# Indirect scatters and accumulates without bounds checks: discarded rows sent to scratch rows in enlarged DRAM tensors

A Trainium2 kernel in raw Bass, reviewed for correctness before it was run.

## The reference

~~~python
import numpy as np
import jax
import jax.numpy as jnp
def _softmax(x, axis=-1):
    return jax.nn.softmax(x, axis=axis)
def _gelu(x):
    return jax.nn.gelu(x, approximate=True)
def _silu(x):
    return jax.nn.silu(x)
def _sigmoid(x):
    return jax.nn.sigmoid(x)
def _layernorm(x, axis=-1, eps=1e-05):
    m = jnp.mean(x, axis=axis, keepdims=True)
    v = jnp.var(x, axis=axis, keepdims=True)
    return (x - m) / jnp.sqrt(v + eps)
def _scatter_add(tgt, idx, src, axis=0):
    return tgt.at[idx].add(src)
def _segment_sum(src, seg, n):
    return jax.ops.segment_sum(src, seg, n)
kernel_name = 'mk_recurrent_d1_jaxref_r4_e20291'
def setup_inputs(seed: int=0):
    np.random.seed(seed)
    _w = jnp.asarray
    def _L0_attn_setup():
        import jax, jax.numpy as jnp
        import numpy as np
        from jax import lax
        B, S, E, SD = (8, 1024, 256, 8)
        def _reference_tuple_inner(x, W_in, b_in, W_g, b_g, W_out, b_out):
            embed_dim = W_in.shape[0]
            combined = jnp.einsum('bse,ec->bsc', x, W_in) + b_in
            embed = combined[..., :embed_dim]
            state_in = combined[..., embed_dim:]
            gate = jax.nn.sigmoid(jnp.einsum('bsc,cd->bsd', combined, W_g) + b_g)
            def step(state, gs):
                g, si = gs
                new = g * state + (1.0 - g) * si
                return (new, new)
            state0 = jnp.zeros((x.shape[0], state_in.shape[-1]), dtype=x.dtype)
            g_t = jnp.moveaxis(gate, 1, 0)
            si_t = jnp.moveaxis(state_in, 1, 0)
            final_state, states = lax.scan(step, state0, (g_t, si_t))
            states = jnp.moveaxis(states, 0, 1)
            out = jnp.einsum('bsc,cd->bsd', jnp.concatenate([embed, states], axis=-1), W_out) + b_out
            return (out, final_state)
        key = jax.random.key(seed)
        ks = jax.random.split(key, 4)
        x = jax.random.normal(ks[0], (B, S, E), dtype=jnp.float32)
        W_in = jax.random.normal(ks[1], (E, E + SD), dtype=jnp.float32) / np.sqrt(E)
        b_in = jnp.zeros((E + SD,), dtype=jnp.float32)
        W_g = jax.random.normal(ks[2], (E + SD, SD), dtype=jnp.float32) / np.sqrt(E + SD)
        b_g = jnp.zeros((SD,), dtype=jnp.float32)
        W_out = jax.random.normal(ks[3], (E + SD, E), dtype=jnp.float32) / np.sqrt(E + SD)
        b_out = jnp.zeros((E,), dtype=jnp.float32)
        return {'x': x, 'W_in': W_in, 'b_in': b_in, 'W_g': W_g, 'b_g': b_g, 'W_out': W_out, 'b_out': b_out}
    _L0_attn_in = _L0_attn_setup()
    def _L0_ffn_setup():
        import jax, jax.numpy as jnp
        import numpy as np
        DIM = 256
        INTER = 256
        E = 32
        K = 4
        G = 8
        LG = 4
        ROUTE_SCALE = 1.0
        CAP_FACTOR = 1.25
        B, S = (4, 512)
        def _gate(xf, wg):
            logits = xf @ wg.T
            scores = jax.nn.softmax(logits, axis=-1)
            sg = scores.reshape(-1, G, E // G)
            group_scores = sg.max(axis=-1)
            _, gtop = jax.lax.top_k(group_scores, LG)
            keep_g = jnp.sum(jax.nn.one_hot(gtop, G, dtype=jnp.float32), axis=1) > 0
            masked = jnp.where(keep_g[:, :, None], sg, -jnp.inf).reshape(-1, E)
            _, idx = jax.lax.top_k(masked, K)
            w = jnp.take_along_axis(scores, idx, axis=1)
            w = w / (w.sum(-1, keepdims=True) + 1e-09) * ROUTE_SCALE
            return (w.astype(xf.dtype), idx)
        def _forward(x, wg, w1, w2, w3, sw1, sw2, sw3):
            shape = x.shape
            xf = x.reshape(-1, DIM)
            N = xf.shape[0]
            cap = max(1, int(CAP_FACTOR * N * K / E))
            w, idx = _gate(xf, wg)
            fe = idx.reshape(-1)
            oh = jax.nn.one_hot(fe, E, dtype=jnp.int32)
            pos = (jnp.cumsum(oh, axis=0) * oh).sum(-1) - 1
            keep = pos < cap
            dest = jnp.where(keep, fe * cap + pos, E * cap)
            tok = jnp.arange(N * K, dtype=jnp.int32) // K
            buf_tok = jnp.full((E * cap + 1,), N, jnp.int32).at[dest].set(tok)[:-1]
            buf_w = jnp.zeros((E * cap + 1,), x.dtype).at[dest].set(w.reshape(-1))[:-1]
            xp = jnp.concatenate([xf, jnp.zeros((1, DIM), x.dtype)], axis=0)
            xe = xp[buf_tok].reshape(E, cap, DIM)
            h = jax.nn.silu(jnp.einsum('ecd,edh->ech', xe, w1)) * jnp.einsum('ecd,edh->ech', xe, w3)
            out = jnp.einsum('ech,ehd->ecd', h, w2) * buf_w.reshape(E, cap, 1)
            y = jnp.zeros((N + 1, DIM), x.dtype).at[buf_tok].add(out.reshape(E * cap, DIM))[:N]
            z = jax.nn.silu(xf @ sw1) * (xf @ sw3) @ sw2
            return (y + z).reshape(shape)
        key = jax.random.key(seed)
        ks = jax.random.split(key, 9)
        sd = DIM ** (-0.5)
        si = INTER ** (-0.5)
        x = jax.random.normal(ks[0], (B, S, DIM), jnp.float32)
        wg = jax.random.normal(ks[1], (E, DIM), jnp.float32) * sd
        w1 = jax.random.normal(ks[2], (E, DIM, INTER), jnp.float32) * sd
        w3 = jax.random.normal(ks[3], (E, DIM, INTER), jnp.float32) * sd
        w2 = jax.random.normal(ks[4], (E, INTER, DIM), jnp.float32) * si
        sw1 = jax.random.normal(ks[5], (DIM, INTER), jnp.float32) * sd
        sw3 = jax.random.normal(ks[6], (DIM, INTER), jnp.float32) * sd
        sw2 = jax.random.normal(ks[7], (INTER, DIM), jnp.float32) * si
        return dict(x=x, wg=wg, w1=w1, w2=w2, w3=w3, sw1=sw1, sw2=sw2, sw3=sw3)
    _L0_ffn_in = _L0_ffn_setup()
    _d = {'L0_attn_x': _L0_attn_in['x'], 'L0_attn_W_in': _L0_attn_in['W_in'], 'L0_attn_b_in': _L0_attn_in['b_in'], 'L0_attn_W_g': _L0_attn_in['W_g'], 'L0_attn_b_g': _L0_attn_in['b_g'], 'L0_attn_W_out': _L0_attn_in['W_out'], 'L0_attn_b_out': _L0_attn_in['b_out'], 'L0_ffn_wg': _L0_ffn_in['wg'], 'L0_ffn_w1': _L0_ffn_in['w1'], 'L0_ffn_w2': _L0_ffn_in['w2'], 'L0_ffn_w3': _L0_ffn_in['w3'], 'L0_ffn_sw1': _L0_ffn_in['sw1'], 'L0_ffn_sw2': _L0_ffn_in['sw2'], 'L0_ffn_sw3': _L0_ffn_in['sw3']}
    _x0 = _d['L0_attn_x']
    _d['L0_attn_x'] = jax.random.normal(jax.random.fold_in(jax.random.key(seed), 1), (4, 2048, 256), dtype=_x0.dtype)
    del _x0
    return _d
def reference(L0_attn_x, L0_attn_W_in, L0_attn_b_in, L0_attn_W_g, L0_attn_b_g, L0_attn_W_out, L0_attn_b_out, L0_ffn_wg, L0_ffn_w1, L0_ffn_w2, L0_ffn_w3, L0_ffn_sw1, L0_ffn_sw2, L0_ffn_sw3):
    def _L0_attn_ref(x, W_in, b_in, W_g, b_g, W_out, b_out):
        import jax, jax.numpy as jnp
        import numpy as np
        from jax import lax
        B, S, E, SD = (8, 1024, 256, 8)
        def _reference_tuple_inner(x, W_in, b_in, W_g, b_g, W_out, b_out):
            embed_dim = W_in.shape[0]
            combined = jnp.einsum('bse,ec->bsc', x, W_in) + b_in
            embed = combined[..., :embed_dim]
            state_in = combined[..., embed_dim:]
            gate = jax.nn.sigmoid(jnp.einsum('bsc,cd->bsd', combined, W_g) + b_g)
            def step(state, gs):
                g, si = gs
                new = g * state + (1.0 - g) * si
                return (new, new)
            state0 = jnp.zeros((x.shape[0], state_in.shape[-1]), dtype=x.dtype)
            g_t = jnp.moveaxis(gate, 1, 0)
            si_t = jnp.moveaxis(state_in, 1, 0)
            final_state, states = lax.scan(step, state0, (g_t, si_t))
            states = jnp.moveaxis(states, 0, 1)
            out = jnp.einsum('bsc,cd->bsd', jnp.concatenate([embed, states], axis=-1), W_out) + b_out
            return (out, final_state)
        return _reference_tuple_inner(x, W_in, b_in, W_g, b_g, W_out, b_out)[0]
    def _L0_ffn_ref(x, wg, w1, w2, w3, sw1, sw2, sw3):
        import jax, jax.numpy as jnp
        import numpy as np
        DIM = 256
        INTER = 256
        E = 32
        K = 4
        G = 8
        LG = 4
        ROUTE_SCALE = 1.0
        CAP_FACTOR = 1.25
        B, S = (4, 512)
        def _gate(xf, wg):
            logits = xf @ wg.T
            scores = jax.nn.softmax(logits, axis=-1)
            sg = scores.reshape(-1, G, E // G)
            group_scores = sg.max(axis=-1)
            _, gtop = jax.lax.top_k(group_scores, LG)
            keep_g = jnp.sum(jax.nn.one_hot(gtop, G, dtype=jnp.float32), axis=1) > 0
            masked = jnp.where(keep_g[:, :, None], sg, -jnp.inf).reshape(-1, E)
            _, idx = jax.lax.top_k(masked, K)
            w = jnp.take_along_axis(scores, idx, axis=1)
            w = w / (w.sum(-1, keepdims=True) + 1e-09) * ROUTE_SCALE
            return (w.astype(xf.dtype), idx)
        def _forward(x, wg, w1, w2, w3, sw1, sw2, sw3):
            shape = x.shape
            xf = x.reshape(-1, DIM)
            N = xf.shape[0]
            cap = max(1, int(CAP_FACTOR * N * K / E))
            w, idx = _gate(xf, wg)
            fe = idx.reshape(-1)
            oh = jax.nn.one_hot(fe, E, dtype=jnp.int32)
            pos = (jnp.cumsum(oh, axis=0) * oh).sum(-1) - 1
            keep = pos < cap
            dest = jnp.where(keep, fe * cap + pos, E * cap)
            tok = jnp.arange(N * K, dtype=jnp.int32) // K
            buf_tok = jnp.full((E * cap + 1,), N, jnp.int32).at[dest].set(tok)[:-1]
            buf_w = jnp.zeros((E * cap + 1,), x.dtype).at[dest].set(w.reshape(-1))[:-1]
            xp = jnp.concatenate([xf, jnp.zeros((1, DIM), x.dtype)], axis=0)
            xe = xp[buf_tok].reshape(E, cap, DIM)
            h = jax.nn.silu(jnp.einsum('ecd,edh->ech', xe, w1)) * jnp.einsum('ecd,edh->ech', xe, w3)
            out = jnp.einsum('ech,ehd->ecd', h, w2) * buf_w.reshape(E, cap, 1)
            y = jnp.zeros((N + 1, DIM), x.dtype).at[buf_tok].add(out.reshape(E * cap, DIM))[:N]
            z = jax.nn.silu(xf @ sw1) * (xf @ sw3) @ sw2
            return (y + z).reshape(shape)
        return _forward(x, wg, w1, w2, w3, sw1, sw2, sw3)
    x = L0_attn_x
    xn = _layernorm(x, axis=-1)
    s = _L0_attn_ref(xn, L0_attn_W_in, L0_attn_b_in, L0_attn_W_g, L0_attn_b_g, L0_attn_W_out, L0_attn_b_out)
    g = _silu(_L0_ffn_ref(xn, L0_ffn_wg, L0_ffn_w1, L0_ffn_w2, L0_ffn_w3, L0_ffn_sw1, L0_ffn_sw2, L0_ffn_sw3))
    x = x + s * g
    return x
_drawn_inputs = setup_inputs
def setup_inputs(seed=0):
    import zlib
    import numpy as np
    out = dict(_drawn_inputs(seed))
    spreads = {'L0_attn_b_in': (0.0, 0.1), 'L0_attn_b_g': (0.0, 0.8), 'L0_attn_b_out': (0.0, 0.1)}
    factors = {'L0_attn_W_g': 3.169}
    for name, (base, spread) in spreads.items():
        noise = np.random.default_rng([zlib.crc32(name.encode()), seed]).standard_normal(out[name].shape)
        drawn = base * np.exp(spread * noise) if base else spread * noise
        out[name] = jnp.asarray(drawn.astype(out[name].dtype))
    for name, factor in factors.items():
        out[name] = (out[name] * factor).astype(out[name].dtype)
    return out
~~~

## The kernel before

This version passed the check below.

Parts that the change does not touch are left out, as marked.

~~~python
import concourse.bass as bass
from concourse import mybir
from contextlib import ExitStack
F32 = mybir.dt.float32
F32R = mybir.dt.float32r
BF16 = mybir.dt.bfloat16
I32 = mybir.dt.int32
U32 = mybir.dt.uint32
ALU = mybir.AluOpType
ACT = mybir.ActivationFunctionType
X = mybir.AxisListType.X
P = 128
D = 256
KD = D // P
B, S = 4, 2048
N = B * S
TILES = N // P
GT = 4
GN = GT * P
GROUPS = N // GN
SD = 8
E = 32
EG = 8
KEEP_GROUPS = 4
K = 4
CAP = int(1.25 * N * K / E)
PAIR = 2 * P
PAIRS = CAP // PAIR - 1
STRIDE = CAP + PAIR
LOGIT_ROW = 64
GATE_COLS = LOGIT_ROW + E
NORM_CHUNKS = ((0,), (1,), (2, 3), (4, 5, 6, 7), (8, 9, 10, 11), (12, 13, 14, 15))
ROW = D + 1 + E
TOK = D
WCOL = D + 1
FAR = 65536.0
CHUNK = 2
CHUNKS = TILES // CHUNK
SLOTS = 4
POOL_ADDS = range(8, CHUNKS - 1, 2)
SOON = 20
STORES_SOON = 8
A_PAIRS = N // PAIR
EPS_LN = 1e-5
EPS_W = 1e-9
MARKER = -8.0
MARK = 8.0
SCATTERS = 16 * GT * K
ALL_SCATTERED = 16 + SCATTERS * (GROUPS // SLOTS)
AHEAD = 2
EARLY = 3
FIRST_SPLITS = (23, 25, 27)
PREFILLS = EARLY * STRIDE // PAIR
NORM_STEPS = 4
ROUTE_STEPS = 32
def build(nc, x, w_in, b_in, w_g, b_g, w_out, b_out, wg, w1, w2, w3, sw1, sw2, sw3, out):
    ctx = ExitStack()
    with ctx:
        def sb(name, shape, dt=F32):
            return ctx.enter_context(nc.sbuf_tensor(name, shape, dt))
        def bank(name):
            return ctx.enter_context(nc.psum_tensor(name, [P, 512], F32))
        def sem(name):
            return ctx.enter_context(nc.semaphore(name))
        slot_rows = nc.dram_tensor("slot_rows", (E * STRIDE, ROW), F32).ap()
        y_dram = nc.dram_tensor("y_sum", (N, D), F32).ap()
        x_flat = x.rearrange("b s c -> (b s) c")
        out_flat = out.rearrange("b s c -> (b s) c")
        x_all = sb("x_all", [P, TILES, D])
        s_all = sb("s_all", [P, TILES, D])
        w_hl = [sb(f"w_hl{n}", [P, 6, KD, D], F32R) for n in range(2)]
        raw = sb("raw", [P, 3, KD * D])
        rows = [sb(f"rows{n}", [P, GT, ROW]) for n in range(SLOTS)]
        xh = sb("xh", [P, KD, GN], F32R)
        xl = sb("xl", [P, KD, GN], F32R)
        act = sb("act", [P, KD * PAIR])
        acth = sb("acth", [P, KD * PAIR], F32R)
        actl = sb("actl", [P, KD * PAIR], F32R)
        yw = sb("yw", [P, 2, D])
        ident = sb("ident", [P, P])
        before = sb("before", [P, P], BF16)
        ones = sb("ones", [P, P], BF16)
        first_row = sb("first_row", [1, E], BF16)
        first_row_f = sb("first_row_f", [P, E])
        row_limit = sb("row_limit", [P, E])
        landed = sb("landed", [1, EARLY * AHEAD * SLOTS], I32)
        token = sb("token", [P, TILES])
        gate_bias = sb("gate_bias", [SD, 1])
        b_in_state = sb("b_in_state", [SD, 1])
        stats = sb("stats", [P, GT, 6])
        mean_var = sb("mean_var", [P, SLOTS * GT, 2])
        sd = sb("sd", [P, SLOTS * GT])
        rstd = sb("rstd", [P, SLOTS * GT])
        shift = sb("shift", [P, SLOTS * GT])
        logits = sb("logits", [P, GT, E])
        ex = sb("ex", [P, GT, E])
        top = sb("top", [P, GT])
        total = sb("total", [P, GT])
        g_max = sb("g_max", [P, GT, EG + 4])
# ... lines 100 to 115 left out
        with ExitStack() as first_phase:
            def sb_first(name, shape, dt=F32R):
                return first_phase.enter_context(nc.sbuf_tensor(name, shape, dt))
# ... lines 119 to 140 left out
        flags_f = logits[0:1, 3, :]
        zero_rows = rows[1][:, 0:2, :]
        row_in = [rows[0][:, 2:4, :], rows[1][:, 2:4, :], rows[2][:, 0:2, :], rows[0][:, 0:2, :], rows[2][:, 2:4, :]]
        y_flat = [yw[:, :, :].rearrange("p t c -> p (t c)")] + [t[:, :] for t in y_more]
        y_out = [flat.rearrange("p (t c) -> p t c", t=2) for flat in y_flat]
# ... lines 146 to 225 left out
        dispatch_ready = sem("dispatch_ready")
        scattered = [sem(f"scattered{n}") for n in range(SLOTS)]
        cnt_ready = sem("cnt_ready")
        count_step = sem("count_step")
        counts_ready = sem("counts_ready")
        zero_ready = sem("zero_ready")
        prefilled = sem("prefilled")
        first_loaded = sem("first_loaded")
# ... lines 234 to 251 left out
        LOADS = 12
# ... lines 253 to 267 left out
        RAW_HOMES, ROW_HOMES, PAIR_HOMES = 2, 6, 11
# ... lines 269 to 275 left out
        def is_zero(v):
            return isinstance(v, int) and v <= 0
        def norm_chunk(g):
            return next(n for n, groups in enumerate(NORM_CHUNKS) if g in groups)
# ... lines 280 to 337 left out
        def _(sp):
# ... lines 339 to 352 left out
            for g in range(2, 6):
                load_x(g)
            sp.wait_ge(zero_ready, 1)
            with sp.Fori(0, PREFILLS) as n:
                sp.dma_start(slot_rows[bass.ds(n * PAIR, PAIR), :].rearrange("(t p) c -> p t c", p=P),
                             zero_rows).then_inc(prefilled, 16)
            for n, w in enumerate((w1, w3, w2)):
                sp.dma_start(first_raw(n), weight_view(w[0, :, :])).then_inc(first_loaded, 16)
            for g in range(6, GROUPS):
                load_x(g)
            def store_z(q):
                sp.wait_ge(z_ready, 2 * q + 2)
                sp.dma_start(y_dram[bass.ds(q * PAIR, PAIR), :].rearrange("(t p) c -> p t c", p=P),
                             yw[:, :, :]).then_inc(z_stored, 16)
            with sp.Fori(0, A_PAIRS - 2) as q:
# ... lines 368 to 376 left out
            def store_zeros(e):
                n = sp.value_load(n_rows[0:1, bass.ds(e, 1)], min_val=0, max_val=CAP)
                stores = sp.value_load(n_zeros[0:1, bass.ds(e, 1)], min_val=1, max_val=PAIRS)
                with sp.Fori(0, stores) as j:
                    row = nc.s_assert_within(e * STRIDE + n + j * PAIR, 0, E * STRIDE - PAIR,
                                             skip_runtime_bounds_check_because="the last store starts before the "
                                             "fifth pair, or there is one store, behind at most CAP rows")
                    sp.dma_start(slot_rows[bass.ds(row, PAIR), :].rearrange("(t p) c -> p t c", p=P),
                                 zero_rows).then_inc(zeros_stored, 16)
                    sp.reg_add(zeros, zeros, 16)
            taken, transposed = sp.alloc_register("sp_taken"), sp.alloc_register("sp_transposed")
            sp.reg_mov(taken, 0)
            sp.reg_mov(transposed, A_PAIRS)
            def rows_landed(e, j):
                first = (e * AHEAD + max(j - 1, 0)) * SLOTS
                return [sp.value_load(landed[0:1, first + n:first + n + 1], min_val=16 + SCATTERS * (n == 0),
                                      max_val=ALL_SCATTERED) for n in range(SLOTS)]
            def ask_rows(e, j, buf):
                sp.dma_start(row_in[buf], slot_rows[bass.ds(e * STRIDE + j * PAIR, PAIR), :]
                             .rearrange("(t p) c -> p t c", p=P)).then_inc(row_loaded[buf], 16)
            def load_early(e, j, buf, freed=0):
                for n, value in enumerate(rows_landed(e, j)):
                    sp.wait_ge(scattered[n], value)
                if freed:
                    sp.wait_ge(xt_ready, A_PAIRS + freed)
                    sp.wait_ge(meta_taken, freed)
                ask_rows(e, j, buf)
            def load_rows(e, j, buf, zeros_too=False, sooner=0):
                sp.reg_add(taken, taken, 1 + sooner)
                sp.reg_add(transposed, transposed, 1 + sooner)
# ... lines 407 to 410 left out
                sp.wait_ge(meta_taken, this_taken)
                ask_rows(e, j, buf)
            def is_fifth(e):
                return sp.value_load(has_fifth[0:1, bass.ds(e, 1)], min_val=0, max_val=1)
            def section(e):
                fifth = is_fifth(e)
                with sp.If(fifth > 0):
                    load_rows(e, PAIRS, PAIRS - 1)
                    load_rows(e + 1, 0, PAIRS, zeros_too=True)
                with sp.If(fifth < 1):
                    load_rows(e + 1, 0, PAIRS - 1, zeros_too=True)
                for n in range(3):
                    if isinstance(e, int) and e == E - 2:
                        load_raw(e + 2, n, 0)
                    else:
                        load_raw(e + 2, n)
                        if n == 0:
                            store_zeros(e + 2)
                    load_rows(e + 1, n + 1, n)
            sp.wait_ge(counts_ready, 1)
            sp.wait_ge(scattered[0], ALL_SCATTERED)
            load_early(0, 0, 3)
            load_early(0, 1, 0)
            store_z(A_PAIRS - 2)
            sp.wait_ge(scattered[1], ALL_SCATTERED)
            load_early(0, 2, 1)
            sp.wait_ge(state_low, A_PAIRS)
            sp.wait_ge(state_high2, A_PAIRS)
            sp.wait_ge(dispatch_ready, GROUPS)
            sp.wait_ge(late_known, 1)
            for n in range(3):
                load_raw(1, n)
            sp.wait_ge(z_ready, 2 * A_PAIRS)
            sp.dma_start(y_dram[(A_PAIRS - 1) * PAIR:, :].rearrange("(t p) c -> p t c", p=P),
                         last_z[:, :, :]).then_inc(last_z_stored, 16)
            load_early(1, 0, 3, 1)
            load_early(1, 1, 0, 2)
            load_raw(2, 0)
            load_early(1, 2, 1, 3)
            load_raw(2, 1)
            load_early(2, 0, 3, 4)
            load_raw(2, 2)
            load_early(2, 1, 0, 5)
            load_raw(3, 0)
            load_early(2, 2, 1, 6)
            load_raw(3, 1)
            load_raw(3, 2)
            sp.wait_ge(counts_ready, 2)
            sp.wait_ge(zero_ready, 2)
            store_zeros(3)
            sp.wait_ge(scattered[2], ALL_SCATTERED)
            sp.wait_ge(scattered[3], ALL_SCATTERED)
            sp.wait_ge(counts_ready, 3)
            ask_rows(2, 3, 2)
            sp.reg_add(taken, taken, 6)
            sp.reg_add(transposed, transposed, 6)
            with sp.Fori(2, E - 2) as e:
                section(e)
            section(E - 2)
            fifth = is_fifth(E - 1)
            with sp.If(fifth > 0):
                load_rows(E - 1, PAIRS, PAIRS - 1)
                load_rows(0, PAIRS - 1, PAIRS)
            with sp.If(fifth < 1):
                load_rows(0, PAIRS - 1, PAIRS - 1)
            for n in range(3):
                load_raw(E + 1, n, 1)
# ... lines 478 to 491 left out
            def load_y(c):
                sp.dma_start(y_buf(c), y_dram[tail_tokens(c), :].rearrange("(t p) c -> p t c", p=P)
                             ).then_inc(y_loaded[c], 16)
            def store_out(c):
# ... lines 496 to 505 left out
                    sp.wait_ge(wh_ready, 3 * (E + 1) + 6)
                    sp.wait_ge(wl_ready, 3 * (E + 1) + 6)
                elif c == ROW_HOMES:
                    sp.wait_ge(xt_ready, transposed_all)
                    sp.wait_ge(meta_taken, taken_all)
                elif c == PAIR_HOMES:
                    sp.wait_ge(y_ready, taken_all * 2)
                sp.wait_ge(sums_done, sums)
                load_y(c)
            for c in range(STORES_SOON):
                store_out(c)
            sp.wait_ge(sums_done, 2)
            for c in range(SOON, CHUNKS):
                load_y(c)
            for c in range(STORES_SOON, CHUNKS):
                store_out(c)
            sp.wait_ge(out_stored, 16 * CHUNKS)
        @block.gpsimd
        def _(pool):
            pool.memset(ident[:, :], 0.0).then_inc(consts_ready, 1)
            pool.memset(before[:, :], 0.0).then_inc(consts_ready, 1)
            pool.memset(ones[:, :], 1.0).then_inc(consts_ready, 1)
            pool.iota(first_row_f[:, :], [[STRIDE, E]], 0, 0, allow_small_or_imprecise_dtypes=True).then_inc(consts_ready, 1)
            pool.iota(row_limit[:, :], [[STRIDE, E]], CAP, 0, allow_small_or_imprecise_dtypes=True).then_inc(consts_ready, 1)
            pool.iota(token[:, :], [[P, TILES]], 0, 1, allow_small_or_imprecise_dtypes=True).then_inc(consts_ready, 1)
            pool.wait_ge(consts_ready, 6)
            pool.affine_select(out=ident[:, :], in_=ident[:, :], compare_op=ALU.not_equal, fill=1.0, base=0,
                               pattern=[[-1, P]], channel_multiplier=1).then_inc(consts_ready, 1)
            pool.affine_select(out=before[:, :], in_=before[:, :], compare_op=ALU.is_ge, fill=1.0, base=0,
                               pattern=[[-1, P]], channel_multiplier=1).then_inc(consts_ready, 1)
            pool.memset(zero_rows[:, :, 0:TOK], 0.0).then_inc(consts_ready, 1)
            pool.memset(zero_rows[:, :, WCOL:ROW], 0.0).then_inc(consts_ready, 1)
            pool.wait_ge(consts_ready, 10)
            pool.memset(zero_rows[:, :, TOK:TOK + 1], FAR).then_inc(zero_ready, 1)
            slot_bound = pool.to_reg(E * STRIDE - 1)
            token_bound = pool.to_reg(N - 1)
            def hold(sm, value):
                pool.wait_ge(sm, value)
                pool.sem_inc(held, 1)
            for n in range(SLOTS):
                pool.dma_start(primer[0:1, :], wg[n:n + 1, 0:1]).then_inc(scattered[n], 16)
                pool.wait_ge(scattered[n], 16)
            pool.wait_ge(prefilled, 16 * PREFILLS)
            count = PairCounter(pool, "pool")
            def add_pair(buf, fifth=False):
                p = count.now()
                for t in range(2):
                    hold(y_ready, 2 * p + t + 3)
                    pool.indirect_dma_start(
                        y_dram, bass.IndirectOffsetOnAxis(y_idx[:, buf, t:t + 1], 0), y_out[buf][:, t, :], None,
                        bounds_check=token_bound, oob_is_err=False, compute_op=ALU.add).then_inc(added[buf], 16)
                count.next(PAIRS if fifth else 0)
            for g in range(GROUPS):
                slot = g % SLOTS
                hold(dispatch_ready, g + 1)
                for t in range(GT):
                    if t == 1:
                        hold(actl_ready, 2 * (2 * g + 2))
                    elif t == 2 and g < GROUPS - 1:
                        hold(h3_ready, 2 * g + 3)
                    elif t == 3 and g < GROUPS - 1:
                        hold(actl_ready, 2 * (2 * g + 3))
                    elif t == 3:
                        pool.wait_ge(z_stored, 16 * (A_PAIRS - 1))
                        pool.wait_ge(last_z_stored, 16)
                        add_pair(0)
                    for k in range(K):
                        if k == K // 2:
                            if t == 0:
                                hold(acth_ready, 2 * (2 * g + 2))
                            elif t == 1 and g < GROUPS - 1:
                                hold(lg_taken, 2 * g + 4)
                            elif t == 2 and g < GROUPS - 1:
                                hold(acth_ready, 2 * (2 * g + 3))
                            elif t == 3 and g < GROUPS - 2:
                                hold(lg_taken, 2 * g + 5)
                        pool.indirect_dma_start(
                            slot_rows, bass.IndirectOffsetOnAxis(dest_idx[slot][:, t, k:k + 1], 0),
                            rows[slot][:, t, :], None, bounds_check=slot_bound, oob_is_err=False
                        ).then_inc(scattered[slot], 16)
            def all_added(e):
                for slot in range(PAIRS):
                    pool.wait_ge(added[slot], adds_done(e, slot))
                pool.wait_ge(added[PAIRS], fifth_adds(count.fifths_now()))
            def section(e, w_slot):
                def body(slot):
                    add_pair(slot, slot == PAIRS)
                    if slot == 0:
                        all_added(e)
                slots(pool, count, body)
            add_pair(1)
            add_pair(2)
            for n in range(EARLY):
                pool.wait_ge(added[n], 32)
            add_pair(3)
            add_pair(PAIRS)
            pool.wait_ge(counts_ready, 3)
            count.load_flags()
            expert_loop(pool, section)
            fifth_of_0, fifth_of_1 = count.flag_behind(0), count.flag_behind(1)
            add_pair(0)
            all_added(E)
            pool.sem_inc(sums_done, 1)
            with pool.If(fifth_of_0 > 0):
                add_pair(PAIRS, True)
            add_pair(1)
            pool.wait_ge(added[1], adds_done(E + 1, 1))
            hold(added[PAIRS], fifth_adds(count.fifths_now()))
            with pool.If(fifth_of_1 > 0):
                add_pair(PAIRS, True)
            add_pair(2)
            pool.wait_ge(added[2], adds_done(E + 1, 2))
            pool.wait_ge(added[PAIRS], fifth_adds(count.fifths_now()))
            pool.sem_inc(sums_done, 1)
            for c in POOL_ADDS:
                pool.wait_ge(gated, c + 1)
                nc.gpsimd.tensor_tensor(s_all[:, tail_tiles(c), :], s_all[:, tail_tiles(c), :],
                                        x_all[:, tail_tiles(c), :], ALU.add).then_inc(out_ready_pool, 1)
        @block.tensor
        def _(pe):
# ... lines 626 to 647 left out
            for m in range(KD):
                for j in range(KD):
                    mm(yb[:, m * SD:m * SD + SD], s_wint[:, j, m * P:m * P + P], s_wg[:, j, :], start=(j == 0), stop=False)
                mm(yb[:, m * SD:m * SD + SD], s_wint8[:, m * P:m * P + P], s_wg8, start=False, stop=True)
            for j in range(KD):
                mm(gb[0:SD, 0:1], s_wg[:, j, :], s_bin[:, j:j + 1], start=(j == 0), stop=False)
            mm(gb[0:SD, 0:1], s_wg8, b_in_state[:, :], start=False, stop=True)
            for j in range(KD):
                mm(ls[0][0:1, 0:D], s_bin[:, j:j + 1], s_wout[:, j, :], start=(j == 0), stop=False)
            mm(ls[0][0:1, 0:D], s_one, s_bout, start=False, stop=True).then_inc(setup_pe, 1)
            def transposes(rows_t):
                for k in range(KD):
# ... lines 660 to 694 left out
            def positions(g):
# ... lines 696 to 699 left out
                for t in range(GT):
                    mm(pos[:, t, :], before[:, :], chosen[:, t, :], start=True, stop=False)
                    for u in range(t):
                        mm(pos[:, t, :], ones[:, :], chosen[:, u, :], start=False, stop=False)
                    mm(pos[:, t, :], ones[:, :], seen[:, :], start=False, stop=False)
                    ins = mm(pos[:, t, :], ones[0:1, :], first_row[:, :], start=False, stop=True)
                ins.then_inc(pos_ready, 1)
            def s_inputs(p):
# ... lines 708 to 717 left out
            def add_states(p, i):
                pe.wait_ge(state_high2, p + 1)
                pe.wait_ge(state_low, p + 1)
                for t in range(2):
                    cols = slice(i * PAIR + t * P, i * PAIR + t * P + P)
                    mm(ls[t][:, 0:D], state_hl[:, cols], wo[:, :], start=False, stop=True).then_inc(ls_ready, 1)
            def transpose_tokens(p):
                pe.wait_ge(xn_ready, 2 * p + 2)
                if p > 0:
                    pe.wait_ge(xh_ready, p)
                    pe.wait_ge(xl_ready, p)
                    pe.wait_ge(lg_taken, p)
                transposes(rows[p // 2 % SLOTS][:, p % 2 * 2:p % 2 * 2 + 2, :])
            def gate_inputs(p):
                pe.wait_ge(xh_ready, p + 1)
# ... lines 733 to 757 left out
            for p in range(A_PAIRS):
# ... lines 759 to 765 left out
                def meanwhile():
# ... lines 767 to 772 left out
                    if p == A_PAIRS - 2:
                        pe.wait_ge(seen_ready, GROUPS)
                        pe.wait_ge(pos_taken, GROUPS - 1)
                        mm(cnt_early, ones[:, 0:1], seen_early[:, 1:GROUPS, :].rearrange("p g e -> p (g e)"),
                           start=True, stop=True).then_inc(cnt_ready, 1)
                    if p == A_PAIRS - 1:
                        pe.wait_ge(counts_ready, 1)
# ... lines 780 to 784 left out
            count = PairCounter(pe, "pe")
            def look_ahead(q, buf, fills):
                pe.wait_ge(row_loaded[buf], fills * 16)
                pe.wait_ge(xh_ready, q + A_PAIRS)
                pe.wait_ge(xl_ready, q + A_PAIRS)
# ... lines 790 to 795 left out
            pe.wait_ge(pos_taken, GROUPS)
            mm(cnt, ones[:, :], seen[:, :], start=True, stop=True).then_inc(cnt_ready, 1)
            def pair(w_slot, next_buf, next_fill, w_before, split=None):
                q = count.now()
# ... lines 800 to 845 left out
        def _(sc):
# ... lines 847 to 853 left out
            sc.dma_start(s_bin, b_in[0:D].rearrange("(k p) -> p k", p=P),
                           allow_slow_non_contiguous=True).then_inc(small_loaded, 16)
            sc.dma_start(b_in_state[:, :], b_in[D:D + SD].rearrange("(p a) -> p a", a=1)).then_inc(small_loaded, 16)
            sc.dma_start(s_bg, b_g.rearrange("(p a) -> p a", a=1)).then_inc(small_loaded, 16)
# ... lines 858 to 862 left out
            def normalise(g, tiles):
                slot = g % SLOTS
                sc.wait_ge(norm_ready, norm_chunk(g) + 1)
                if g >= SLOTS:
                    sc.wait_ge(scattered[slot], g // SLOTS * SCATTERS + 16)
                elif g == 1:
                    sc.wait_ge(prefilled, 16 * PREFILLS)
# ... lines 870 to 1038 left out
        def _(ve):
# ... lines 1040 to 1070 left out
            def variances(chunk):
                cols = norm_cols(chunk)
                ve.wait_ge(mean_ready, (NORM_CHUNKS[chunk][-1] + 1) * GT)
                v.tensor_scalar(sd[:, cols], mean_var[:, cols, 1], EPS_LN, None, ALU.add).then_inc(var_ready, 1)
            def norm_link(ins, value):
                ins.then_inc(norm_step, 1)
# ... lines 1077 to 1112 left out
            ve.wait_ge(setup_pe, 3)
            done(v.tensor_scalar(gate_bias[:, :], gb[0:SD, 0:1], s_bg, 0.5, ALU.add, ALU.mult))
            ve.wait_ge(setup_act, 6)
            done(v.tensor_tensor(wgl[:, :, 0:SD], yb[:, 0:KD * SD].rearrange("p (k c) -> p k c", k=KD),
# ... lines 1117 to 1140 left out
            def recurrence(p, i, starts):
                ve.wait_ge(gate_ready, p + 1)
                v.scalar_tensor_tensor(omg, gb[32:32 + SD, 0:PAIR], b_in_state[:, :], omg, ALU.add, ALU.mult
                                       ).then_inc(gated_in, 1)
                if not is_zero(p):
# ... lines 1146 to 1150 left out
                v.tensor_tensor_scan(states[:, region(i)], gate, omg, 0.0 if starts else states[:, before:before + 1],
                                     ALU.mult, ALU.add).then_inc(states_ready, 1)
            def states_low(p, i):
                ve.wait_ge(state_high, p + 1)
# ... lines 1155 to 1161 left out
            def route_unlinked(g, ins):
                step[0] += 1
                ins.then_inc(route_step, 1)
            def over(ap, shape):
                return ap.to_broadcast(shape)
            def route_centre(g):
                assert step[0] in (0, ROUTE_STEPS), step[0]
# ... lines 1169 to 1173 left out
            def route_groups(g, slot):
# ... lines 1175 to 1182 left out
                step[0] += GT
                v.tensor_copy(rows[slot][:, :, TOK], token[:, g * GT:g * GT + GT])
            def mark_best(g, marked, values, best):
                settled(route_step, g * ROUTE_STEPS + step[0])
# ... lines 1187 to 1191 left out
            def route_experts(g):
                mark_best(g, g_marked, g_max, g_top)
                route_link(g, v.tensor_scalar(g_keep[:, :, :], g_marked[:, :, 0:EG], MARK, -4.0, ALU.is_lt, ALU.mult))
                route_unlinked(g, v.tensor_tensor(masked[:, :, 0:E].rearrange("p t (g e) -> p t g e", g=EG),
                                                  ex[:, :, :].rearrange("p t (g e) -> p t g e", g=EG),
                                                  over(g_keep[:, :, :].unsqueeze(3), [P, GT, EG, E // EG]), ALU.add))
            def route_chosen(g):
                settled(route_step, g * ROUTE_STEPS + step[0])
# ... lines 1200 to 1204 left out
            def route_weights(g, slot):
                ve.wait_ge(chosen_ready, g + 1)
                route_link(g, v.tensor_tensor(sel[:, :, :], ex[:, :, :], chosen[:, :, :], ALU.mult))
                route_link(g, v.reduce_sum(sel_sum[:, :], sel[:, :, :], X))
                route_link(g, v.scalar_tensor_tensor(sel_sum[:, :], total[:, :], EPS_W, sel_sum[:, :], ALU.mult, ALU.add))
                route_link(g, v.reciprocal(sel_sum[:, :], sel_sum[:, :]))
                v.tensor_tensor(rows[slot][:, :, WCOL:ROW], sel[:, :, :],
                                over(sel_sum[:, :].unsqueeze(2), [P, GT, E]), ALU.mult).then_inc(route_step, 1)
                step[0] += 1
            def route_place(g):
                ve.wait_ge(pos_ready, g + 1)
                route_link(g, v.tensor_tensor(dest[:, :, :], pos, over(row_limit[:, :].unsqueeze(1), [P, GT, E]),
                                              ALU.is_ge))
                v.scalar_tensor_tensor(dest[:, :, :], dest[:, :, :], FAR, pos, ALU.mult, ALU.add).then_inc(pos_taken, 1)
                with nc.allow_low_precision(reason="small whole numbers"):
                    route_unlinked(g, v.reduce_sum(seen_new[:, :], chosen[:, :, :].rearrange("p t e -> p e t"), X))
                ve.wait_ge(pos_taken, g + 1)
                route_unlinked(g, v.scalar_tensor_tensor(dest[:, :, :], dest[:, :, :], 1.0, chosen[:, :, :],
                                                         ALU.add, ALU.mult))
            def route_send(g, slot):
                settled(route_step, g * ROUTE_STEPS + step[0])
                for t in range(GT):
                    v.max(dest_top[:, t, :], dest[:, t, :]).then_inc(route_step, 1)
                step[0] += GT
                ve.wait_ge(route_step, g * ROUTE_STEPS + step[0])
                v.tensor_scalar(dest_idx[slot][:, :, :], dest_top[:, :, 0:K], -1.0, None, ALU.add
                                ).then_inc(dispatch_ready, 1)
                if g < GROUPS - 1:
                    v.tensor_tensor(seen_early[:, g + 1, :], seen_early[:, g, :], seen_new[:, 0:EARLY], ALU.add)
                v.tensor_tensor(seen[:, :], seen[:, :], seen_new[:, :], ALU.add).then_inc(seen_ready, 1)
                assert step[0] == ROUTE_STEPS, step[0]
            steps = [0]
            def count_link(ins):
                steps[0] += 1
                ins.then_inc(count_step, 1)
                ve.wait_ge(count_step, steps[0])
            def count_early():
                ve.wait_ge(cnt_ready, 1)
                for j in range(AHEAD):
                    dst = needed.rearrange("p (e j g) -> p j e g", e=EARLY, j=AHEAD)[:, j, :, 1:GROUPS]
                    count_link(v.tensor_scalar(dst, cnt_early.rearrange("p (g e) -> p e g", e=EARLY),
                                               float(PAIR * (j + 2)), None, ALU.is_lt))
                count_link(v.reduce_sum(needed_sum.rearrange("p (j n) -> p j n", n=SLOTS),
                                        needed.rearrange("p (j m n) -> p j n m", m=GROUPS // SLOTS, n=SLOTS), X))
                v.tensor_scalar(landed[:, :], needed_sum, float(SCATTERS), 16.0, ALU.mult, ALU.add
                                ).then_inc(counts_ready, 1)
            def mark_late():
                first, second = (needed[:, (e * AHEAD + 1) * GROUPS + 1:(e * AHEAD + 2) * GROUPS] for e in range(2))
                count_link(v.tensor_tensor(first, first, second, ALU.mult))
                v.tensor_scalar(last_sums[:, 0:GROUPS - 1], first, -1.0, 2.0, ALU.mult, ALU.add).then_inc(late_known, 1)
            def zeros_again():
                ve.wait_ge(scattered[1], ALL_SCATTERED)
                v.memset(zero_rows[:, :, 0:TOK], 0.0)
                v.memset(zero_rows[:, :, WCOL:ROW], 0.0)
                v.memset(zero_rows[:, :, TOK:TOK + 1], FAR).then_inc(zero_ready, 1)
            def count_rows():
                ve.wait_ge(cnt_ready, 2)
                count_link(v.tensor_scalar(counts, cnt, float(CAP), None, ALU.min))
                count_link(v.tensor_scalar(n_zeros_f, counts, float(PAIR), 1.0, ALU.is_lt, ALU.add))
                for m in range(2, PAIRS):
                    count_link(v.tensor_scalar(n_tmp, counts, float(PAIR * m), None, ALU.is_lt))
                    count_link(v.tensor_tensor(n_zeros_f, n_zeros_f, n_tmp, ALU.add))
                count_link(v.tensor_copy(n_rows[:, :], counts[0:1, :]))
                v.tensor_copy(n_zeros[:, :], n_zeros_f[0:1, :]).then_inc(counts_ready, 1)
            def count_fifths():
                count_link(v.tensor_scalar(flags_f, counts[0:1, :], float(PAIR * PAIRS), None, ALU.is_gt))
                count_link(v.tensor_copy(has_fifth, flags_f))
                width = 1
                while width < E // 2:
                    cols = E - 2 * width + 1
                    count_link(v.scalar_tensor_tensor(flags_f[:, 0:cols], flags_f[:, width:width + cols],
                                                      float(2 ** width), flags_f[:, 0:cols], ALU.mult, ALU.add))
                    width *= 2
                v.tensor_copy(flags[:, :], flags_f).then_inc(counts_ready, 1)
            xlow(0, region(0))
            split_low(w_hl[1], 1)
            norm_prepare(1)
            norm_finish(1)
            recurrence(0, 0, True)
            statistics(2)
            states_low(0, 0)
            statistics(3)
            variances(2)
            for p in range(A_PAIRS):
                g, i = divmod(p, 2)
                slot = g % SLOTS
                has_next = p < A_PAIRS - 1
                if i == 0 and g in (3, 7, 11):
# ... lines 1293 to 1340 left out
            count = PairCounter(ve, "dve")
            def take_meta(q, buf, fills):
                ve.wait_ge(row_loaded[buf], fills * 16)
                v.tensor_copy(meta[:, bass.ds(q % 4, 1), :, :].rearrange("p a t c -> p (a t) c"),
                              row_in[buf][:, :, TOK:ROW]).then_inc(meta_taken, 1)
            def take_y_before(q, e, buf, uses, z=None):
                ve.wait_ge(down_ready, q + A_PAIRS)
                if z is not None:
                    ve.wait_ge(*z)
                if not is_zero(uses):
                    ve.wait_ge(added[buf], uses)
                for t in range(2):
                    m = meta[:, bass.ds((q + 3) % 4, 1), t, :].rearrange("p a c -> p (a c)")
                    v.tensor_copy(y_idx[:, buf, t:t + 1], m[:, 0:1])
                    v.tensor_scalar(y_out[buf][:, t, :], yb[:, t * D:t * D + D], m[:, bass.ds(e + 1, 1)], None,
                                    ALU.mult).then_inc(y_ready, 1)
            take_meta(0, PAIRS - 1, 1)
# ... lines 1358 to 1386 left out
            count_rows()
            pair(0, 1, None, splits=(0,), w_next=1, split=7, after_down=True)
            pair(1, 1, (0, 0, 0, (z_stored, 16 * (A_PAIRS - 1))), splits=(1,), w_next=1, split=7)
            zeros_again()
            pair(3, 2, (0, 1, 0), splits=(2,), w_next=1, split=7)
            pair(0, 2, (0, 2, 0), splits=(0,), w_next=0, split=10, after_down=True)
            count_fifths()
            pair(1, 2, (1, 3, 0), splits=(1,), w_next=0, split=10)
# ... lines 1395 to 1398 left out
            pair(0, next_fills(E, 0), (E - 1, 0, adds_before(E, 0)), splits=(2,), w_next=1, split=E * 3 + 7,
                 after_down=True, at_once=(0, 1))
            with ve.If(count.flag_behind(0) > 0):
                pair(1, next_fills(E, 1), (0, PAIRS, fifth_adds(count.fifths_now())), slot=PAIRS)
# ... lines 1403 to 1406 left out
            for c in range(CHUNKS):
# ... lines 1408 to 1410 left out
                if c not in POOL_ADDS:
                    ve.wait_ge(gated, c + 1)
                    v.tensor_tensor(res, res, x_all[:, tail_tiles(c), :], ALU.add).then_inc(out_ready, 1)
SETUP_ACT = 8
SETUP_DVE = 8
DVE_CONSTS = 11
_INS = ["L0_attn_x", "L0_attn_W_in", "L0_attn_b_in", "L0_attn_W_g", "L0_attn_b_g", "L0_attn_W_out", "L0_attn_b_out",
        "L0_ffn_wg", "L0_ffn_w1", "L0_ffn_w2", "L0_ffn_w3", "L0_ffn_sw1", "L0_ffn_sw2", "L0_ffn_sw3"]
def kernel(**inputs):
# ... lines 1420 to 1424 left out
    for name in _INS:
        a = np.ascontiguousarray(inputs[name])
        arrays[name] = a
        args.append(nc.dram_tensor(name, a.shape, mybir.dt.from_np(a.dtype), kind="ExternalInput").ap())
    out = nc.dram_tensor("out", (B, S, D), F32, kind="ExternalOutput").ap()
# ... lines 1430 to 1433 left out
~~~

## The change

The dispatch scatter and the weighted add back into `y_sum` used to discard rows by giving them an index past a bounds-check register. This version drops both bounds checks and makes `slot_rows` and `y_sum` large enough that every such index is a real row that nobody reads back into a result. The token column of the zero rows now counts up from `FAR` instead of repeating one value, so that the empty rows of one pair go to different scratch rows.

~~~diff
--- before.py
+++ after.py
@@ -61,10 +61,10 @@
         def bank(name):
             return ctx.enter_context(nc.psum_tensor(name, [P, 512], F32))
         def sem(name):
             return ctx.enter_context(nc.semaphore(name))
-        slot_rows = nc.dram_tensor("slot_rows", (E * STRIDE, ROW), F32).ap()
-        y_dram = nc.dram_tensor("y_sum", (N, D), F32).ap()
+        slot_rows = nc.dram_tensor("slot_rows", (int(FAR) + E * STRIDE + N, ROW), F32).ap()
+        y_dram = nc.dram_tensor("y_sum", (int(FAR) + 2 * P, D), F32).ap()
         x_flat = x.rearrange("b s c -> (b s) c")
         out_flat = out.rearrange("b s c -> (b s) c")
         x_all = sb("x_all", [P, TILES, D])
         s_all = sb("s_all", [P, TILES, D])
@@ -440,9 +440,9 @@
             sp.wait_ge(late_known, 1)
             for n in range(3):
                 load_raw(1, n)
             sp.wait_ge(z_ready, 2 * A_PAIRS)
-            sp.dma_start(y_dram[(A_PAIRS - 1) * PAIR:, :].rearrange("(t p) c -> p t c", p=P),
+            sp.dma_start(y_dram[(A_PAIRS - 1) * PAIR:N, :].rearrange("(t p) c -> p t c", p=P),
                          last_z[:, :, :]).then_inc(last_z_stored, 16)
             load_early(1, 0, 3, 1)
             load_early(1, 1, 0, 2)
             load_raw(2, 0)
@@ -535,11 +535,10 @@
                                pattern=[[-1, P]], channel_multiplier=1).then_inc(consts_ready, 1)
             pool.memset(zero_rows[:, :, 0:TOK], 0.0).then_inc(consts_ready, 1)
             pool.memset(zero_rows[:, :, WCOL:ROW], 0.0).then_inc(consts_ready, 1)
             pool.wait_ge(consts_ready, 10)
-            pool.memset(zero_rows[:, :, TOK:TOK + 1], FAR).then_inc(zero_ready, 1)
-            slot_bound = pool.to_reg(E * STRIDE - 1)
-            token_bound = pool.to_reg(N - 1)
+            pool.iota(zero_rows[:, :, TOK:TOK + 1], [[P, 2]], int(FAR), 1, allow_small_or_imprecise_dtypes=True
+                      ).then_inc(zero_ready, 1)
             def hold(sm, value):
                 pool.wait_ge(sm, value)
                 pool.sem_inc(held, 1)
             for n in range(SLOTS):
@@ -552,9 +551,9 @@
                 for t in range(2):
                     hold(y_ready, 2 * p + t + 3)
                     pool.indirect_dma_start(
                         y_dram, bass.IndirectOffsetOnAxis(y_idx[:, buf, t:t + 1], 0), y_out[buf][:, t, :], None,
-                        bounds_check=token_bound, oob_is_err=False, compute_op=ALU.add).then_inc(added[buf], 16)
+                        compute_op=ALU.add).then_inc(added[buf], 16)
                 count.next(PAIRS if fifth else 0)
             for g in range(GROUPS):
                 slot = g % SLOTS
                 hold(dispatch_ready, g + 1)
@@ -580,10 +579,9 @@
                             elif t == 3 and g < GROUPS - 2:
                                 hold(lg_taken, 2 * g + 5)
                         pool.indirect_dma_start(
                             slot_rows, bass.IndirectOffsetOnAxis(dest_idx[slot][:, t, k:k + 1], 0),
-                            rows[slot][:, t, :], None, bounds_check=slot_bound, oob_is_err=False
-                        ).then_inc(scattered[slot], 16)
+                            rows[slot][:, t, :], None).then_inc(scattered[slot], 16)
             def all_added(e):
                 for slot in range(PAIRS):
                     pool.wait_ge(added[slot], adds_done(e, slot))
                 pool.wait_ge(added[PAIRS], fifth_adds(count.fifths_now()))
@@ -1255,9 +1253,9 @@
             def zeros_again():
                 ve.wait_ge(scattered[1], ALL_SCATTERED)
                 v.memset(zero_rows[:, :, 0:TOK], 0.0)
                 v.memset(zero_rows[:, :, WCOL:ROW], 0.0)
-                v.memset(zero_rows[:, :, TOK:TOK + 1], FAR).then_inc(zero_ready, 1)
+                v.tensor_scalar(zero_rows[:, :, TOK], token[:, 0:2], FAR, None, ALU.add).then_inc(zero_ready, 1)
             def count_rows():
                 ve.wait_ge(cnt_ready, 2)
                 count_link(v.tensor_scalar(counts, cnt, float(CAP), None, ALU.min))
                 count_link(v.tensor_scalar(n_zeros_f, counts, float(PAIR), 1.0, ALU.is_lt, ALU.add))
~~~

## The check

The check is the build for the chip, then a run in the instruction-level simulator with its race detector on. The run must end, and the outputs must be finite and agree with the reference within bounds. The ways it can end:

A. it passes
B. a data race: two accesses to the same memory (SBUF, PSUM or DRAM) that nothing orders, a PSUM bank conflict among them
C. a semaphore race: a wait that different increments can meet, or an increment or clear that is not ordered with a wait and can change what the wait sees
D. deadlock or hang: instructions wait on each other for ever, whether the build finds the cycle, the simulator stops, or the run times out
E. NaN or inf turns up in an output or on the way
F. wrong values: finite, but they differ from the reference by more than the check allows
G. a read of memory that was never written or still holds another tile's data, or an access out of bounds
H. the build refuses the kernel: no space, an operand or instruction that the hardware rules do not allow, or a check of the builder such as low-precision accumulation
I. the chip stops the program with an error

## The review, before the run

**Range of the scatter index.** CAP = 1280, STRIDE = 1536 and E*STRIDE = 49152. An overflowing token gets `dest*FAR + pos`, at most 65536 + 31*1536 + 8191 = 121343. `slot_rows` now has 65536 + 49152 + 8192 = 122880 rows, so it fits. All values are exact in fp32. `before`, `seen` and `first_row` are untouched. Two overflow rows could coincide only if an expert's position reached 1536 + 1280 = 2816, against a mean load of 1024. Nothing loads rows at or above `FAR`, and the `s_assert_within` limits still use E*STRIDE.

**Range of the add index.** A filled row carries `token`, below 8192. An empty row carries FAR + t*128 + p, at most 65791. `y_dram` has 65792 rows.

**The marker values.** `pool.iota(zero_rows[:, :, TOK:TOK + 1], [[P, 2]], int(FAR), 1, ...)` writes two elements per partition, FAR + 128t + p. The trailing size-1 dimension against a one-dimensional pattern is a small builder risk. `zeros_again` adds FAR to `token[:, 0:2]`, which is also 128t + p, so both sources agree. `token` was finished long before, and `route_groups` already reads it.

**Ordering around zero_rows.** The two Pool memsets are waited by `consts_ready` 10 before the iota. `zero_ready` still counts 1, then 2. `zeros_again` still waits for `scattered[1]` at ALL_SCATTERED. SP still waits `zero_ready` 2 before `store_zeros(3)`. Safe.

**Semaphores.** Each indirect DMA gives 16 to `scattered` or `added`, with as many DMAs as before. No wait value changes. `held` is untouched.

**Shape.** `y_dram[(A_PAIRS - 1) * PAIR:N, :]` is needed because the tensor grew, and it again gives 256 rows. `store_z` uses an explicit extent. `load_y` uses `tail_tokens(c)`, which stays under N. No shown line still uses `slot_bound` or `token_bound`.

**Duplicates inside one add.** Each DMA covers 128 consecutive slot rows. The markers run modulo 256 from the start of each store or prefill, so no scratch row repeats inside one DMA. The Trainium skill's DMA page says a repeated destination in one accumulate loses additions.

**Scratch rows shared between adds.** All experts share the same 256 scratch rows. Across experts, `all_added(e)` after slot 0 waits for every earlier add, and the opening does so with `pool.wait_ge(added[n], 32)`.

Inside one expert, pairs are in flight together.
- With 768 <= n < 1024, only pair 3 has empty rows.
- With 1024 < n < 1280, only the fifth pair has them.
- With n < 768, pairs 2 and 3 both do. For n = 700, a single store sequence gives slot rows 700..767 and 956..1023 the same markers FAR+0..67, so two unordered read-modify-writes would meet.

The group limit never removes a global top-4 expert. Loads should therefore spread by about 90 around 1024, from the norms of `wg` plus sampling. 768 is almost three deviations down, perhaps a 6% chance over 32 experts.

**Least trusted place.** `compute_op=ALU.add` reads its destination, and nothing writes `y_dram[FAR:]`. The first add with empty rows reads NaN fill, adds 0 and stores NaN there. About half the experts, and most fifth pairs, do this.

The NaN stays in rows no `load_y` touches, and the DMA moves nothing back to SBUF, so outputs remain finite. The code closes the path to the output. It does not close the chance that the simulator objects to the accumulate's own read or result. One zeroing DMA over those 256 rows would have removed the doubt.

**Numerics.** Live rows and sums are as before. Discarded rows still contribute nothing.

Chances: A 45%, B 9%, C 1%, D 1%, E 21%, F 1%, G 17%, H 4%, I 1%.

Forecast: A

## The result

The version passed the check. It also gave the right result on a Trainium2 chip.

## An earlier try

An earlier version of this change failed with a data race:

~~~text
RaceCondition: Single-core race (core 0)
READ(y_sum) without proper synchronization with prior op WRITE(y_sum) that updates added0 to 80, but this READ only waited on added0 >= 64. Both are SDMA packets (numbered per (queue, engine) ring, over the whole run, in the order their producers registered them): prior is packet #280 on SWDGE queue 0 (qPoolDynamic) engine 0; current is packet #281 on SWDGE queue 0 (qPoolDynamic) engine 0: same ring (engine 0), but no packet from #280 up to (not including) #281 carries DMB, and a bit on the later packet itself orders nothing before it. Remedy: DMB on the earlier packet (or one between them) if [cut]
Prior Instruction I-2570 :  PL DMACopy out=[dt.float32@y_sum_set:[[256, 65664], [1, 256]]] in=[dt.float32@yw_set:[[512, 128], [1, 256]], dt.uint32@y_idx_set:[[10, 128], [1, 1]], R[Pool_last_index_2568]] queue=qPoolDynamic mode=Copy oob_is_err=True cce_op=AluOpType.add single_packet=False ant_dge_precooked=False  update:S[added0]+=16
[cut]
~~~

From that version to this one:

~~~diff
--- before.py
+++ after.py
@@ -57,19 +57,19 @@
     ctx = ExitStack()
     with ctx:
         def sb(name, shape, dt=F32):
             return ctx.enter_context(nc.sbuf_tensor(name, shape, dt))
         def bank(name):
             return ctx.enter_context(nc.psum_tensor(name, [P, 512], F32))
         def sem(name):
             return ctx.enter_context(nc.semaphore(name))
         slot_rows = nc.dram_tensor("slot_rows", (int(FAR) + E * STRIDE + N, ROW), F32).ap()
-        y_dram = nc.dram_tensor("y_sum", (int(FAR) + P, D), F32).ap()
+        y_dram = nc.dram_tensor("y_sum", (int(FAR) + 2 * P, D), F32).ap()
         x_flat = x.rearrange("b s c -> (b s) c")
         out_flat = out.rearrange("b s c -> (b s) c")
         x_all = sb("x_all", [P, TILES, D])
         s_all = sb("s_all", [P, TILES, D])
         w_hl = [sb(f"w_hl{n}", [P, 6, KD, D], F32R) for n in range(2)]
         raw = sb("raw", [P, 3, KD * D])
         rows = [sb(f"rows{n}", [P, GT, ROW]) for n in range(SLOTS)]
         xh = sb("xh", [P, KD, GN], F32R)
         xl = sb("xl", [P, KD, GN], F32R)
@@ -530,19 +530,19 @@
             pool.iota(token[:, :], [[P, TILES]], 0, 1, allow_small_or_imprecise_dtypes=True).then_inc(consts_ready, 1)
             pool.wait_ge(consts_ready, 6)
             pool.affine_select(out=ident[:, :], in_=ident[:, :], compare_op=ALU.not_equal, fill=1.0, base=0,
                                pattern=[[-1, P]], channel_multiplier=1).then_inc(consts_ready, 1)
             pool.affine_select(out=before[:, :], in_=before[:, :], compare_op=ALU.is_ge, fill=1.0, base=0,
                                pattern=[[-1, P]], channel_multiplier=1).then_inc(consts_ready, 1)
             pool.memset(zero_rows[:, :, 0:TOK], 0.0).then_inc(consts_ready, 1)
             pool.memset(zero_rows[:, :, WCOL:ROW], 0.0).then_inc(consts_ready, 1)
             pool.wait_ge(consts_ready, 10)
-            pool.iota(zero_rows[:, :, TOK:TOK + 1], [[0, 2]], int(FAR), 1, allow_small_or_imprecise_dtypes=True
+            pool.iota(zero_rows[:, :, TOK:TOK + 1], [[P, 2]], int(FAR), 1, allow_small_or_imprecise_dtypes=True
                       ).then_inc(zero_ready, 1)
             def hold(sm, value):
                 pool.wait_ge(sm, value)
                 pool.sem_inc(held, 1)
             for n in range(SLOTS):
                 pool.dma_start(primer[0:1, :], wg[n:n + 1, 0:1]).then_inc(scattered[n], 16)
                 pool.wait_ge(scattered[n], 16)
             pool.wait_ge(prefilled, 16 * PREFILLS)
             count = PairCounter(pool, "pool")
@@ -1248,19 +1248,19 @@
                                 ).then_inc(counts_ready, 1)
             def mark_late():
                 first, second = (needed[:, (e * AHEAD + 1) * GROUPS + 1:(e * AHEAD + 2) * GROUPS] for e in range(2))
                 count_link(v.tensor_tensor(first, first, second, ALU.mult))
                 v.tensor_scalar(last_sums[:, 0:GROUPS - 1], first, -1.0, 2.0, ALU.mult, ALU.add).then_inc(late_known, 1)
             def zeros_again():
                 ve.wait_ge(scattered[1], ALL_SCATTERED)
                 v.memset(zero_rows[:, :, 0:TOK], 0.0)
                 v.memset(zero_rows[:, :, WCOL:ROW], 0.0)
-                v.tensor_scalar(zero_rows[:, :, TOK], over(token[:, 0:1], [P, 2]), FAR, None, ALU.add).then_inc(zero_ready, 1)
+                v.tensor_scalar(zero_rows[:, :, TOK], token[:, 0:2], FAR, None, ALU.add).then_inc(zero_ready, 1)
             def count_rows():
                 ve.wait_ge(cnt_ready, 2)
                 count_link(v.tensor_scalar(counts, cnt, float(CAP), None, ALU.min))
                 count_link(v.tensor_scalar(n_zeros_f, counts, float(PAIR), 1.0, ALU.is_lt, ALU.add))
                 for m in range(2, PAIRS):
                     count_link(v.tensor_scalar(n_tmp, counts, float(PAIR * m), None, ALU.is_lt))
                     count_link(v.tensor_tensor(n_zeros_f, n_zeros_f, n_tmp, ALU.add))
                 count_link(v.tensor_copy(n_rows[:, :], counts[0:1, :]))
                 v.tensor_copy(n_zeros[:, :], n_zeros_f[0:1, :]).then_inc(counts_ready, 1)
~~~

## Which parts matter

Each of these was run through the same check:

- the change without its part at lines 444 to 444 (from `sp.dma_start(y_dram[(A_PAIRS - 1) * PAIR:, :].rearrange("(t p) c -> p `) of the kernel before: was refused by the build ("AssertionError: in_.size() = 65536, out.size() = 14811136 in_.shape = (128, 2, 256), out.shape = (128, 452, 256) /   line 1428, in kernel: build(nc, *args, out) /   line 337, in build: @block.sync")

## Why

The version passed the simulator check and gave the right result on a chip. With both bounds checks gone, four things must hold: every index names a real row, no index repeats inside one DMA, unordered DMAs never meet in a row, and nothing reads the discard rows back into a result.

**Rows of the scatter.** An overflowing token gets `dest*FAR + pos`. The largest `pos` is 31*1536 + 8191 = 55807, so the index is at most 121343. `slot_rows` has `int(FAR) + E * STRIDE + N` = 122880 rows. Two overflow rows could coincide only if an expert's position reached 1536 + 1280 = 2816. Whether any token overflowed in the run is not shown.

**Rows of the add.** An empty row's token is FAR + 128t + p, at most 65791. `y_dram` has `int(FAR) + 2 * P` = 65792 rows. The instruction printed for the earlier try shows `oob_is_err=True`, so by that setting an index past the end would be an error and not a skip.

**The two halves of a pair.** `add_pair` issues two accumulating DMAs, t = 0 and t = 1. Between them stands only `hold(y_ready, 2 * p + t + 3)`, which waits for Vector and not for the first DMA. They must therefore touch different rows.

The earlier try used `[[0, 2]]` and `over(token[:, 0:1], [P, 2])`, with `y_dram` of FAR + P rows. Its markers repeated every 128 rows, so two empty rows 128 apart named one scratch row. The tool reported a READ of `y_sum` against a WRITE that brings `added0` to 80, while the reader had waited only for 64.

Each DMA adds 16, so 80 is the fifth DMA on buffer 0: the t = 0 half of that buffer's third pair. The reader's instruction is cut off. The adjacent packet on the same ring and the wait of 64 fit the t = 1 half of the same pair.

With `[[P, 2]]`, `token[:, 0:2]` and `2 * P` rows, markers repeat only every 256 rows. Any 256 consecutive empty rows written by prefills or by one expert's stores are then distinct. That covers both halves of a pair, and this version passed.

**Agreement of the two sources.** `zeros_again` rewrites the marker column on Vector. `token[:, 0:2]` is 128t + p, so adding `FAR` gives the same numbers as the Pool iota. SP waits `zero_ready` 2 before `store_zeros(3)`.

**The last z store.** The slice `y_dram[(A_PAIRS - 1) * PAIR:N, :]` is required. Without the `N`, the build refused the kernel with `in_.size() = 65536, out.size() = 14811136`: the open slice takes 65792 - 7936 = 57856 rows instead of 256.

**Unwritten scratch rows.** Nothing shown writes `y_dram[FAR:]` before an accumulate reads it. The check did not object, and final loads go through `tail_tokens(c)`, whose definition is left out. What the simulator held in those rows is not shown.

**Not settled.** An expert with fewer than 768 rows has empty rows with equal markers in two of its pairs. Whether something always orders those two pairs depends partly on lines left out. Whether this input has such an expert is not shown, and other inputs are not run.

## On a chip

A chip run of this version gave the right result, so what stays open is other inputs and other timings. The Trainium skill's page on DMA bandwidth and descriptors says that an accumulate reads its destination and writes it later, so a write landing in between is lost. By the code, such a loss in rows at or above `FAR` would touch only data that no shown line loads, while token rows depend on the waits on `added`.

## The review in hindsight

The forecast was right. It was decided by the range arithmetic (121343 against 122880 rows, 65791 against 65792), by the agreement of the two marker sources, and by the point that no `load_y` reaches the scratch rows. The review also saw that the `N` in the slice was needed, which the build without it confirmed.

There is one real gap. The review wrote that "The markers run modulo 256 from the start of each store or prefill, so no scratch row repeats inside one DMA." Markers that repeat every 128 rows would also be unique inside one DMA of 128 consecutive rows. A test for repeats inside one DMA alone would have cleared the earlier, racing try.

The risk lay between the t = 0 and t = 1 DMAs of a single `add_pair`, which only a hold on `y_ready` separates. The review went from one DMA to different pairs and never named the two halves. The modulo-256 fact it already held closes that case too.

It trusted the accumulate on unwritten rows least, and the run showed no complaint there. Its doubt about experts below 768 rows was well worked out, and the pass does not refute it for other inputs.

## What to carry to other kernels

When a bounds check that skips rows is replaced by real discard rows, those rows become memory that the race detector follows. Give distinct rows to all DMAs that can be in flight together, not only to the rows of one DMA; the earlier try raced because its markers repeated every 128 rows. Recompute the largest index against the new tensor size, and look for every open-ended slice of a tensor that grew, since one of them, left open, stopped the build in the run without that part. The Trainium skill's DMA page adds that two accumulates on the same bytes need a semaphore wait between them, even on one queue.
